# Two-layer graph network: masked cosine attention, normalised adjacency aggregation, row normalisation

A Trainium2 kernel in raw Bass, and a series of changes to it. Each change is traced through the code, then its result is given.

SP streams the 32 row groups of `adj` through two halves of `land`; Scalar casts each piece to bytes in `adj_bytes` and sums degrees, and PE transposes the bytes as words so that `adjT` can be read back as fp8. For each row group PE forms cosine scores from fp16 high and low parts, Vector masks them and takes the row maximum, Scalar applies the exponential, and PE transposes the result and multiplies it by `x_parts` into `ps_acc`. The loops run as a software pipeline: while row r attends, row r + 1 is scored and row r + 2 is cast. Then PE multiplies the adjacency by the scaled x into the four banks of `ps_e`, Vector and Scalar normalise each row, and a second layer applies the weights, the adjacency, a relu and a second normalisation. Counting semaphores between the five instruction streams order every hand-over.

## The inputs

The reference program's inputs, by name, type and shape:

~~~text
x: float32 [4096, 128]
adj: float32 [4096, 4096]
L0_gnn_t: float32 []
L0_gnn_alpha: float32 []
L0_gnn_beta: float32 []
L1_gnn_weights: float32 [128, 128]
~~~

## The kernel

This version passes the check below.

~~~python
from contextlib import ExitStack
import concourse.bass as bass
from concourse import mybir
ALU = mybir.AluOpType
ACT = mybir.ActivationFunctionType
AX = mybir.AxisListType
F32 = mybir.dt.float32
F16 = mybir.dt.float16
F8 = mybir.dt.float8e4
U8 = mybir.dt.uint8
U32 = mybir.dt.uint32
I32 = mybir.dt.int32
P = 128
K = 4
BANK = 512
BYTE_ONE = 64.0
BYTE_F8 = 2.0
XN_SCALE = 64.0
E_SCALE = 4096.0
X_SCALE = 4096.0
W_SCALE = 128.0
LN_EPS = 1e-5
MIN_NORM = 1e-8
LOWEST = -3.0e38
def two_layer_gnn(nc, x, adj, alpha, beta, weights, out):
    N, D = x.shape
    R = N // P
    B = R // K
    CH = 1024
    C = N // CH
    TC = CH // P
    H = N // BANK
    TH = BANK // P
    LAG = 3
    G = 4
    assert D == P and C == 4 and H == 8 and R == 32 and B == 8
    with ExitStack() as ctx:
        def sb(name, shape, dt):
            return ctx.enter_context(nc.sbuf_tensor(name, shape, dt))
        def psum(name, shape, dt):
            return ctx.enter_context(nc.psum_tensor(name, shape, dt))
        def sem(name):
            return ctx.enter_context(nc.semaphore(name))
        adjT = sb("adjT", [P, R, B, P], U32)
        land = sb("land", [P, 2, CH], F32)
        adj_bytes = sb("adj_bytes", [P, 2, N], U8)
        x_parts = sb("x_parts", [P, R, 2 * D], F16)
        xn_parts = sb("xn_parts", [P, 2, N], F16)
        xn_signed = sb("xn_signed", [P, 2, 2, P], F16)
        scores = sb("scores", [P, N], F32)
        u = sb("u", [P, R, D], F32)
        eT_parts = sb("eT_parts", [P, 4, 2, BANK], F16)
        ident = sb("ident", [P, P], F32)
        col = sb("col", [P, 29], F32)
        norm = sb("norm", [P, R], F32)
        deg = sb("deg", [P, C, R], F32)
        dis = sb("dis", [P, R], F32)
        dis_out = sb("dis_out", [P, R], F32)
        cmax = sb("cmax", [P, H], F32)
        csum = sb("csum", [P, C], F32)
        stats = sb("stats", [P, 6], F32)
        mv = sb("mv", [P, 2, 2], F32)
        def c(n):
            return col[:, n:n + 1]
        alpha_c, beta_c, e_alpha, sigma, u_scale, abs_beta = (c(n) for n in range(6))
        neg_max, total, r_total, gain = (c(n) for n in range(6, 10))
        attn_scale, x_up, dif_scale, w_up, w_down, eps_c = (c(n) for n in range(10, 16))
        great = col[:, 16:18]
        pow2 = col[:, 18:20]
        rpow2 = col[:, 20:22]
        std = col[:, 22:24]
        sign_beta, top = c(24), c(25)
        table_loads = [c(26), c(27), c(28)]
        rstd = sb("rstd", [P, 2], F32)
        norm_r = sb("norm_r", [P, R], F32)
        ps_s = psum("ps_s", [P, 2, BANK], F32)
        ps_e = psum("ps_e", [P, 4, BANK], F32)
        ps_acc = psum("ps_acc", [P, BANK], F32)
        ps_at = psum("ps_at", [P, BANK], F32)
        x_loaded = [sem(f"x_loaded{q}") for q in range(C)]
        small_loaded = sem("small_loaded")
        eps_set = sem("eps_set")
        w_loaded = sem("w_loaded")
        land_full = [sem("land_full0"), sem("land_full1")]
        x_again = [sem(f"x_again{q}") for q in range(C)]
        ident_zero = sem("ident_zero")
        ident_done = sem("ident_done")
        squares_done = sem("squares_done")
        norms2_done = sem("norms2_done")
        root_done = sem("root_done")
        dve_step = sem("dve_step")
        rnorm_done = sem("rnorm_done")
        xn_done = [sem(f"xn_done{q}") for q in range(C)]
        hi_scaled = sem("hi_scaled")
        xnt_turned = sem("xnt_turned")
        xnt_hi = sem("xnt_hi")
        xnt_lo = sem("xnt_lo")
        sign_done = sem("sign_done")
        signed = sem("signed")
        top_done = sem("top_done")
        great_done = sem("great_done")
        great_turned = sem("great_turned")
        great_diag = sem("great_diag")
        great_spread = sem("great_spread")
        scales_done = sem("scales_done")
        alpha_exp = sem("alpha_exp")
        sigma_done = sem("sigma_done")
        x_scaled = sem("x_scaled")
        x_hi = sem("x_hi")
        x_lo = sem("x_lo")
        u_init = sem("u_init")
        cast_done = sem("cast_done")
        adj_turned = sem("adj_turned")
        adj_stored = sem("adj_stored")
        s_done = sem("s_done")
        scores_done = sem("scores_done")
        max_done = sem("max_done")
        exp_done = sem("exp_done")
        e_turned = sem("e_turned")
        e_hi = sem("e_hi")
        e_lo = sem("e_lo")
        attn_part = sem("attn_part")
        u_half = sem("u_half")
        attn_read = sem("attn_read")
        total_done = sem("total_done")
        deg_done = sem("deg_done")
        deg_root = sem("deg_root")
        dis_done = sem("dis_done")
        y_done = sem("y_done")
        y_hi = sem("y_hi")
        y_lo = sem("y_lo")
        staged = sem("staged")
        rows_done = sem("rows_done")
        sums_read = sem("sums_read")
        hi_added = sem("hi_added")
        bn_done = sem("bn_done")
        var_done = sem("var_done")
        std_done = sem("std_done")
        rstd_done = sem("rstd_done")
        x1_done = sem("x1_done")
        x1_turned = sem("x1_turned")
        x1_kept = sem("x1_kept")
        out_done = sem("out_done")
        x1t_done = sem("x1t_done")
        xw_done = sem("xw_done")
        xw_hi = sem("xw_hi")
        xw_lo = sem("xw_lo")
        relu_done = sem("relu_done")
        out_stored = sem("out_stored")
        x_v = x.rearrange("(b p k) d -> p b (k d)", p=P, k=K)
        out_v = out.rearrange("(b p k) d -> b p (k d)", p=P, k=K)
        adj_v = adj.rearrange("(b p k) j -> b k p j", p=P, k=K)
        u_b = u[:, :, :].rearrange("p (b k) d -> p b (k d)", k=K)
        x_again_at = ([land[:, q, :].rearrange("p (r d) -> p r d", d=D) for q in range(2)]
                      + [adj_bytes[:, q, :].bitcast(F32).rearrange("p (r d) -> p r d", d=D) for q in range(2)])
        y_parts = xn_parts[:, :, :].rearrange("p a (r d) -> p r a d", d=D)
        x1t = scores[:, 0:2 * P].rearrange("p (a d) -> p a d", d=P)
        x1_now = scores[:, 2 * P:6 * P].rearrange("p (a d) -> p a d", d=P)
        wts = scores[:, 6 * P:7 * P]
        summed = scores[:, 7 * P:9 * P].rearrange("p (a d) -> p a d", d=P)
        xw_ps = [ps_acc, ps_at]
        wts_early = eT_parts[:, 0, 0, 0:2 * P].bitcast(F32)
        ones2 = eT_parts[0:2, 1, 1, 0:2 * P].bitcast(F32)
        mean = [mv[:, q, 0:1] for q in range(2)]
        var = [mv[:, q, 1:2] for q in range(2)]
        words = [adj_bytes[:, q, :].bitcast(F32) for q in range(2)]
        stage = [adj_bytes[:, q, :].bitcast(U32) for q in range(2)]
        stage8 = [adj_bytes[:, q, :].bitcast(F8).rearrange("p (b i k) -> p b i k", b=B, k=K) for q in range(2)]
        adjT8 = [adjT[:, r, :, :].rearrange("p b i -> p (b i)").bitcast(F8)
                 .rearrange("p (b i k) -> p b i k", b=B, k=K) for r in range(G)]
        adjT_rows = adjT[:, :, :, :].rearrange("p r b i -> p r (b i)")
        block = ctx.enter_context(nc.Block())
        @block.sync
        def _(sp):
            sp.dma_start(u_b[:, 0:2, :], x_v[:, 0:2, :]).then_inc(x_loaded[0], 16)
            sp.dma_start(alpha_c, alpha.rearrange("(a o) -> a o", o=1).to_broadcast([P, 1])).then_inc(small_loaded, 16)
            sp.dma_start(beta_c, beta.rearrange("(a o) -> a o", o=1).to_broadcast([P, 1])).then_inc(small_loaded, 16)
            for q in range(1, C):
                sp.dma_start(u_b[:, 2 * q:2 * q + 2, :], x_v[:, 2 * q:2 * q + 2, :]).then_inc(x_loaded[q], 16)
            sp.dma_start(wts_early, weights).then_inc(w_loaded, 16)
            def land_piece(b, k, i):
                sp.dma_start(land[:, i % 2, :], adj_v[b, k, :, i * CH:(i + 1) * CH]).then_inc(land_full[i % 2], 16)
            for k in range(K):
                for i in range(C):
                    if k * C + i >= 2:
                        sp.wait_ge(cast_done, k * C + (i - 1))
                    land_piece(0, k, i)
            with sp.Fori(1, B) as b:
                for k in range(K):
                    for i in range(C):
                        sp.wait_ge(cast_done, b * (K * C) + (k * C + i - 1))
                        land_piece(b, k, i)
            for q in range(C):
                if q < 2:
                    sp.wait_ge(cast_done, C * R - 1 + q)
                else:
                    sp.wait_ge(scores_done, (R - 3 + q) * H)
                    sp.wait_ge(adj_turned, (R - 3 + q) * 2)
                sp.dma_start(x_again_at[q].rearrange("p (b k) d -> p b (k d)", b=2),
                             x_v[:, 2 * q:2 * q + 2, :]).then_inc(x_again[q], 16)
            sp.wait_ge(e_turned, R * H)
            sp.dma_start(wts, weights).then_inc(w_loaded, 16)
            with sp.Fori(0, B) as b:
                sp.wait_ge(out_done, b * K + K)
                sp.dma_start(out_v[b], u_b[:, b, :]).then_inc(out_stored, 16)
            sp.wait_ge(out_stored, 16 * B)
        @block.gpsimd
        def _(pool):
            nc.gpsimd.memset(ones2, 1.0)
            nc.gpsimd.memset(ident[:, :], 0.0).then_inc(ident_zero, 1)
            pool.wait_ge(ident_zero, 1)
            nc.gpsimd.affine_select(out=ident[:, :], in_=ident[:, :], compare_op=ALU.not_equal, fill=1.0, base=0,
                                    pattern=[[-1, P]], channel_multiplier=1).then_inc(ident_done, 1)
            def unit_rows(q):
                pool.wait_ge(rnorm_done, q + 1)
                nc.gpsimd.tensor_tensor(
                    scores[:, q * CH:(q + 1) * CH].rearrange("p (r d) -> p r d", d=D), u[:, q * TC:(q + 1) * TC, :],
                    norm_r[:, q * TC:(q + 1) * TC].unsqueeze(2).to_broadcast([P, TC, D]),
                    ALU.mult).then_inc(xn_done[q], 1)
            def sign_block(r, q, first=False):
                if not first:
                    pool.wait_ge(s_done, r * H - H)
                nc.gpsimd.tensor_tensor(xn_signed[:, q, :, :], xn_parts[:, :, bass.ds(r * P, P)],
                                        sign_beta.unsqueeze(2).to_broadcast([P, 2, P]), ALU.mult).then_inc(signed, 1)
            unit_rows(1)
            unit_rows(3)
            pool.wait_ge(sign_done, 1)
            pool.wait_ge(xnt_lo, 1)
            sign_block(0, 0, first=True)
            sign_block(1, 1, first=True)
            pool.wait_ge(scales_done, 1)
            for q in range(C):
                x_q, x_both = u[:, q * TC:(q + 1) * TC, :], x_parts[:, q * TC:(q + 1) * TC, :]
                pool.wait_ge(xn_done[q], 1)
                nc.gpsimd.tensor_scalar(x_q, x_q, x_up, 1.0, ALU.mult, ALU.mult).then_inc(x_scaled, 1)
                pool.wait_ge(x_scaled, q + 1)
                nc.gpsimd.tensor_scalar(x_both[:, :, 0:D], x_q, 1.0, 1.0, ALU.mult, ALU.mult).then_inc(x_hi, 1)
                pool.wait_ge(x_hi, q + 1)
                nc.gpsimd.tensor_tensor(x_both[:, :, D:2 * D], x_q, x_both[:, :, 0:D], ALU.subtract).then_inc(x_lo, 1)
            pool.wait_ge(sigma_done, 1)
            for q in range(C):
                pool.wait_ge(x_lo, q + 1)
                v = u[:, q * TC:(q + 1) * TC, :].rearrange("p r d -> p (r d)")
                nc.gpsimd.tensor_scalar(v, v, u_scale, 1.0, ALU.mult, ALU.mult).then_inc(u_init, 1)
            with pool.Fori(2, R - 1, 2) as r:
                sign_block(r, 0)
                sign_block(r + 1, 1)
            pool.wait_ge(dis_done, 1)
            for q in range(C):
                pool.wait_ge(x_again[q], 16)
                y_q = x_again_at[q]
                nc.gpsimd.tensor_tensor(y_q, y_q, norm_r[:, q * TC:(q + 1) * TC].unsqueeze(2).to_broadcast([P, TC, D]),
                                        ALU.mult).then_inc(y_done, 1)
                pool.wait_ge(y_done, q + 1)
                pool.wait_ge(s_done, (R - 1) * H + 2 * q + 2)
                nc.gpsimd.tensor_scalar(y_parts[:, q * TC:(q + 1) * TC, 0, :], y_q, 1.0, 1.0,
                                        ALU.mult, ALU.mult).then_inc(y_hi, 1)
        @block.scalar
        def _(act):
            def squares(q):
                act.wait_ge(x_loaded[q], 16)
                nc.scalar.activation(scores[:, q * CH:(q + 1) * CH],
                                     u[:, q * TC:(q + 1) * TC, :].rearrange("p r d -> p (r d)"),
                                     ACT.Square).then_inc(squares_done, 1)
            def norm_root(q):
                act.wait_ge(norms2_done, q + 1)
                nc.scalar.activation(norm[:, q * TC:(q + 1) * TC], norm[:, q * TC:(q + 1) * TC], ACT.Sqrt,
                                     scale=1.0 / (XN_SCALE * XN_SCALE)).then_inc(root_done, 1)
            act.wait_ge(eps_set, 1)
            nc.scalar.activation(table_loads[0], eps_c, ACT.Sqrt)
            squares(0)
            squares(1)
            for q in range(C):
                norm_root(q)
                if q + 2 < C:
                    squares(q + 2)
            def cast(r, q, i):
                act.wait_ge(land_full[i % 2], r * 32 + 16 * (i // 2 + 1))
                nc.scalar.activation(adj_bytes[:, q, i * CH:(i + 1) * CH], land[:, i % 2, :], ACT.Copy,
                                     scale=BYTE_ONE, accum_out=deg[:, i, bass.ds(r, 1)]).then_inc(cast_done, 1)
            for g in range(H):
                act.wait_ge(xnt_turned, g + 1)
                nc.scalar.activation(xn_parts[:, 0, g * BANK:(g + 1) * BANK], ps_e[:, g % 4, :],
                                     ACT.Copy).then_inc(xnt_hi, 1)
                if g % 2 == 1:
                    cast(0, 0, g // 2)
            act.wait_ge(small_loaded, 32)
            nc.scalar.activation(e_alpha, alpha_c, ACT.Exp, scale=-1.0).then_inc(alpha_exp, 1)
            act.wait_ge(scales_done, 1)
            for q in range(C - 1):
                cast(1, 1, q)
            def exps(r, i):
                if i == 0:
                    act.wait_ge(max_done, r + 1)
                nc.scalar.activation(scores[:, i * CH:(i + 1) * CH], scores[:, i * CH:(i + 1) * CH], ACT.Exp,
                                     bias=neg_max, scale=abs_beta, accum_out=csum[:, i:i + 1]).then_inc(exp_done, 1)
            def e_high(r, h, start):
                act.wait_ge(e_turned, r * H + (h + 1))
                if not (start and h < 4):
                    act.wait_ge(attn_part, r * H + (h - 3))
                nc.scalar.activation(eT_parts[:, h % 4, 0, :], ps_e[:, h % 4, :], ACT.Copy,
                                     scale=E_SCALE).then_inc(e_hi, 1)
            CASTS = (3, 4, 6, 7)
            def row(r, q, start=False):
                exps(r, 0)
                exps(r, 1)
                if start:
                    cast(1, 1, C - 1)
                for h in range(H):
                    e_high(r, h, start)
                    if h == 1:
                        exps(r, 2)
                    if h == 2:
                        exps(r, 3)
                    if h in CASTS:
                        cast(r + 2, q, CASTS.index(h))
            def late_row(r, q):
                exps(r, 0)
                exps(r, 1)
                for h in range(H):
                    e_high(r, h, False)
                    if h == 1:
                        exps(r, 2)
                    if h == 2:
                        exps(r, 3)
                    if r == R - 2 and h == 3:
                        act.wait_ge(deg_done, 1)
                        nc.scalar.activation(dis[:, :], dis[:, :], ACT.Sqrt).then_inc(deg_root, 1)
                    if h == H - 2:
                        nc.scalar.activation(table_loads[1 + q], eps_c, ACT.Sqrt if q else ACT.Exp)
            row(0, 0, start=True)
            row(1, 1)
            with act.Fori(2, R - 3, 2) as r:
                row(r, 0)
                row(r + 1, 1)
            late_row(R - 2, 0)
            late_row(R - 1, 1)
            def root(r, q, base):
                act.wait_ge(var_done, r + (base + 1))
                nc.scalar.activation(std[:, q:q + 1], var[q], ACT.Sqrt, bias=eps_c).then_inc(std_done, 1)
            def turned_out(r, n):
                act.wait_ge(x1_done, r + 1)
                nc.scalar.activation(u[:, r, :], x1_now[:, n, :], ACT.Copy).then_inc(x1_kept, 1)
                act.wait_ge(x1_turned, r + 1)
                nc.scalar.activation(x1t[:, n % 2, :], ps_s[:, n % 2, 0:P], ACT.Copy).then_inc(x1t_done, 1)
            def xw_high(r, n):
                act.wait_ge(xw_done, r + 1)
                nc.scalar.activation(x_parts[:, r, 0:D], xw_ps[n % 2][:, 0:P], ACT.Copy,
                                     scale=w_up).then_inc(xw_hi, 1)
            def step(r, n, lag):
                if lag >= 5:
                    xw_high(r - 5, (n + 3) % G)
                if lag >= 4:
                    turned_out(r - 4, n)
                root(r, n % 2, 0)
            for r in range(2 * G):
                step(r, r % G, r)
            with act.Fori(2 * G, R - G + 1, G) as r:
                for n in range(G):
                    step(r + n, n, 5)
            for r in range(R - G, R):
                xw_high(r - 1, (r - 1) % G)
                turned_out(r, r % G)
            xw_high(R - 1, (R - 1) % G)
            def sum_high(r, n):
                act.wait_ge(rows_done, r + (R + 1))
                nc.scalar.activation(summed[:, n % 2, :], ps_e[:, n, 0:D], ACT.Copy, scale=w_down).then_inc(hi_scaled, 1)
            sum_high(0, 0)
            for r in range(1, G):
                sum_high(r, r)
                root(r - 1, (r - 1) % 2, R)
            with act.Fori(G, R - G + 1, G) as r:
                for n in range(G):
                    sum_high(r + n, n)
                    root(r + (n - 1), (n + 1) % 2, R)
            root(R - 1, 1, R)
        @block.vector
        def _(dve):
            steps = [0]
            def link(ins):
                steps[0] += 1
                ins.then_inc(dve_step, 1)
                dve.wait_ge(dve_step, steps[0])
            nc.vector.memset(eps_c, LN_EPS).then_inc(eps_set, 1)
            nc.vector.memset(top, 0.0).then_inc(xw_lo, 2)
            dve.wait_ge(small_loaded, 32)
            link(nc.vector.tensor_scalar(sign_beta, beta_c, 0.0, 2.0, ALU.is_ge, ALU.mult))
            link(nc.vector.tensor_scalar(sign_beta, sign_beta, -1.0, None, ALU.add))
            nc.vector.tensor_scalar(abs_beta, beta_c, sign_beta, None, ALU.mult).then_inc(sign_done, 1)
            def norms2(q):
                dve.wait_ge(squares_done, q + 1)
                link(nc.vector.tensor_reduce(norm[:, q * TC:(q + 1) * TC],
                                             scores[:, q * CH:(q + 1) * CH].rearrange("p (r d) -> p r d", d=D),
                                             AX.X, ALU.add))
                nc.vector.tensor_scalar(norm[:, q * TC:(q + 1) * TC], norm[:, q * TC:(q + 1) * TC],
                                        MIN_NORM * MIN_NORM, None, ALU.max).then_inc(norms2_done, 1)
            def rnorm(q):
                dve.wait_ge(root_done, q + 1)
                nc.vector.reciprocal(norm_r[:, q * TC:(q + 1) * TC], norm[:, q * TC:(q + 1) * TC]).then_inc(rnorm_done, 1)
            def unit_rows(q):
                dve.wait_ge(rnorm_done, q + 1)
                nc.vector.tensor_tensor(
                    scores[:, q * CH:(q + 1) * CH].rearrange("p (r d) -> p r d", d=D), u[:, q * TC:(q + 1) * TC, :],
                    norm_r[:, q * TC:(q + 1) * TC].unsqueeze(2).to_broadcast([P, TC, D]),
                    ALU.mult).then_inc(xn_done[q], 1)
            def xnt_low(g):
                dve.wait_ge(xnt_hi, g + 1)
                nc.vector.tensor_tensor(xn_parts[:, 1, g * BANK:(g + 1) * BANK], ps_e[:, g % 4, :],
                                        xn_parts[:, 0, g * BANK:(g + 1) * BANK], ALU.subtract).then_inc(xnt_lo, 1)
            norms2(0)
            norms2(1)
            rnorm(0)
            rnorm(1)
            unit_rows(0)
            norms2(2)
            norms2(3)
            rnorm(2)
            unit_rows(2)
            rnorm(3)
            xnt_low(0)
            xnt_low(1)
            dve.wait_ge(w_loaded, 16)
            link(nc.vector.tensor_reduce(great[:, 1:2], wts_early, AX.X, ALU.max, apply_absolute_value=True))
            nc.vector.tensor_reduce(great[:, 0:1], norm[:, :], AX.X, ALU.max).then_inc(great_done, 1)
            xnt_low(2)
            xnt_low(3)
            dve.wait_ge(great_turned, 1)
            link(nc.vector.tensor_reduce(top[0:2, :], ps_at[0:2, 0:P], AX.X, ALU.max))
            nc.vector.tensor_scalar(pow2[0:2, :], ident[0:2, 0:2], top[0:2, :], None,
                                    ALU.mult).then_inc(great_diag, 1)
            xnt_low(4)
            xnt_low(5)
            dve.wait_ge(great_spread, 1)
            link(nc.vector.tensor_scalar(pow2, ps_at[:, 2 * P:2 * P + 2], 1e-30, 1e30, ALU.max, ALU.min))
            link(nc.vector.tensor_scalar(pow2.bitcast(I32), pow2.bitcast(I32), 0x7F800000, None, ALU.bitwise_and))
            link(nc.vector.reciprocal(rpow2, pow2))
            nc.vector.tensor_scalar(x_up, rpow2[:, 0:1], X_SCALE / XN_SCALE, None, ALU.mult).then_inc(scales_done, 1)
            dve.wait_ge(scales_done, 1)
            xnt_low(6)
            xnt_low(7)
            def store_adj(r, g):
                dve.wait_ge(adj_turned, 2 * r + (g + 1))
                nc.vector.tensor_copy(adjT_rows[:, r, g * BANK:(g + 1) * BANK],
                                      ps_at[:, :].bitcast(U32)).then_inc(adj_stored, 1)
            def mask(r, q, h, start=False):
                dve.wait_ge(s_done, r * H + (h + 1))
                if not start:
                    dve.wait_ge(e_turned, r * H + (h + 1 - H))
                dve.wait_ge(cast_done, r * C + (h // 2 + 1))
                o = h * BANK
                nc.vector.tensor_tensor_reduce(
                    scores[:, o:o + BANK].rearrange("p (k q) -> p k q", k=K),
                    ps_s[:, h % 2, :].rearrange("p (k q) -> p k q", k=K),
                    adj_bytes[:, q, o:o + BANK].rearrange("p (q k) -> p k q", k=K),
                    1.0 / (XN_SCALE * XN_SCALE * BYTE_ONE), LOWEST, ALU.mult, ALU.max, cmax[:, h:h + 1]
                ).wait_op(sign_done, 1, "sem-ge").then_inc(scores_done, 1)
            def row_max(r):
                dve.wait_ge(scores_done, r * H + H)
                nc.vector.tensor_reduce(top, cmax[:, :], AX.X, ALU.max, negate=True).then_inc(top_done, 1)
                dve.wait_ge(top_done, r + 1)
                nc.vector.tensor_scalar(neg_max, top, abs_beta, None, ALU.mult).then_inc(max_done, 1)
            def e_low(r, h):
                dve.wait_ge(e_hi, r * H + (h + 1))
                nc.vector.scalar_tensor_tensor(eT_parts[:, h % 4, 1, :], ps_e[:, h % 4, :], E_SCALE,
                                               eT_parts[:, h % 4, 0, :], ALU.mult, ALU.subtract).then_inc(e_lo, 1)
            def attn_add(r):
                dve.wait_ge(attn_part, r * H + H)
                dve.wait_ge(total_done, 3 * r + 3)
                nc.vector.scalar_tensor_tensor(u[:, r, :], ps_acc[:, 0:D], gain, u[:, r, :],
                                               ALU.mult, ALU.add).then_inc(u_half, 1)
                dve.wait_ge(u_half, r + 1)
                nc.vector.scalar_tensor_tensor(u[:, r, :], ps_acc[:, D:2 * D], gain, u[:, r, :],
                                               ALU.mult, ALU.add).then_inc(attn_read, 1)
            def total_step(r, n):
                if n == 0:
                    dve.wait_ge(exp_done, r * C + C)
                    ins = nc.vector.tensor_reduce(total, csum[:, :], AX.X, ALU.add)
                elif n == 1:
                    dve.wait_ge(total_done, 3 * r + 1)
                    ins = nc.vector.reciprocal(r_total, total)
                else:
                    dve.wait_ge(total_done, 3 * r + 2)
                    ins = nc.vector.tensor_scalar(gain, r_total, attn_scale, None, ALU.mult)
                ins.then_inc(total_done, 1)
            store_adj(0, 0)
            for h in range(H):
                mask(0, 0, h, start=True)
                if h == 1:
                    store_adj(0, 1)
            row_max(0)
            dve.wait_ge(alpha_exp, 1)
            link(nc.vector.tensor_scalar(sigma, e_alpha, 1.0, None, ALU.add))
            link(nc.vector.reciprocal(sigma, sigma))
            nc.vector.tensor_scalar(u_scale, pow2[:, 0:1], sigma, -XN_SCALE / X_SCALE,
                                    ALU.mult, ALU.mult).then_inc(sigma_done, 1)
            link(nc.vector.tensor_scalar(w_up, rpow2[:, 1:2], W_SCALE, None, ALU.mult))
            link(nc.vector.tensor_scalar(w_down, pow2[:, 1:2], 1.0 / (W_SCALE * BYTE_F8), None, ALU.mult))
            link(nc.vector.tensor_scalar(dif_scale, pow2[:, 0:1], XN_SCALE / (X_SCALE * BYTE_F8), None, ALU.mult))
            link(nc.vector.tensor_scalar(attn_scale, pow2[:, 0:1], sigma, XN_SCALE / (X_SCALE * E_SCALE),
                                         ALU.mult, ALU.mult))
            def row(r, q, start=False, degrees=False):
                for h in range(H):
                    if degrees and h == 2:
                        dve.wait_ge(cast_done, C * R)
                        link(nc.vector.tensor_reduce(dis[:, :], deg[:, :, :].rearrange("p a r -> p r a"), AX.X, ALU.add))
                        nc.vector.tensor_scalar(dis[:, :], dis[:, :], 1.0 / BYTE_ONE, 1.0,
                                                ALU.mult, ALU.max).then_inc(deg_done, 1)
                    if degrees and h == 5:
                        dve.wait_ge(deg_root, 1)
                        link(nc.vector.reciprocal(dis[:, :], dis[:, :]))
                        nc.vector.tensor_scalar(norm_r[:, :], dis[:, :], x_up, None, ALU.mult).then_inc(dis_done, 1)
                        nc.vector.tensor_scalar(dis_out[:, :], dis[:, :], dif_scale, None, ALU.mult).then_inc(dis_done, 1)
                    if h == 2 and not start:
                        attn_add(r - 1)
                    mask(r + 1, 1 - q, h)
                    if h == H - 1:
                        row_max(r + 1)
                    if h in (0, 2):
                        store_adj(r + 1, h // 2)
                    e_low(r, h)
                    if 4 <= h <= 6:
                        total_step(r, h - 4)
            def stage_block(r, q):
                nc.vector.tensor_copy(stage[q], adjT_rows[:, r, :]).then_inc(staged, 1)
            def y_low(q):
                dve.wait_ge(y_hi, q + 1)
                nc.vector.tensor_tensor(y_parts[:, q * TC:(q + 1) * TC, 1, :], x_again_at[q],
                                        y_parts[:, q * TC:(q + 1) * TC, 0, :], ALU.subtract).then_inc(y_lo, 1)
            row(0, 0, start=True)
            dve.wait_ge(u_init, C)
            row(1, 1)
            with dve.Fori(2, R - 3, 2) as r:
                row(r, 0)
                row(r + 1, 1)
            row(R - 2, 0, degrees=True)
            y_low(0)
            y_low(1)
            for h in range(H):
                if h == 2:
                    attn_add(R - 2)
                if h == 5:
                    y_low(2)
                e_low(R - 1, h)
                if 4 <= h <= 6:
                    total_step(R - 1, h - 4)
            y_low(3)
            attn_add(R - 1)
            dve.wait_ge(y_lo, C)
            stage_block(G, 0)
            stage_block(G + 1, 1)
            dve.wait_ge(dis_done, 2)
            def spread(r, q, base):
                dve.wait_ge(relu_done if base else sums_read, r + 1)
                nc.vector.bn_stats(stats[:, :], u[:, r, :]).wait_op(sign_done, 1, "sem-ge").then_inc(bn_done, 1)
                dve.wait_ge(bn_done, r + (base + 1))
                nc.vector.bn_aggr(mv[:, q, :], stats[:, :]).wait_op(sign_done, 1, "sem-ge").then_inc(var_done, 1)
            def head0(r, n):
                nc.vector.scalar_tensor_tensor(u[:, r, :], ps_e[:, n, 0:D], dis_out[:, bass.ds(r, 1)], u[:, r, :],
                                               ALU.mult, ALU.add).then_inc(hi_added, 1)
                dve.wait_ge(hi_added, r + 1)
                nc.vector.scalar_tensor_tensor(u[:, r, :], ps_e[:, n, D:2 * D], dis_out[:, bass.ds(r, 1)], u[:, r, :],
                                               ALU.mult, ALU.add).then_inc(sums_read, 1)
                spread(r, n % 2, 0)
            def head1(r, n):
                dve.wait_ge(hi_scaled, r + 1)
                nc.vector.scalar_tensor_tensor(summed[:, n % 2, :], ps_e[:, n, D:2 * D], w_down, summed[:, n % 2, :],
                                               ALU.mult, ALU.add).then_inc(sums_read, 1)
                dve.wait_ge(sums_read, r + (R + 1))
                nc.vector.scalar_tensor_tensor(u[:, r, :], summed[:, n % 2, :], 0.0, u[:, r, :],
                                               ALU.max, ALU.add).then_inc(relu_done, 1)
                spread(r, n % 2, R)
            def normalise(r, n, base, wait=True):
                q = n % 2
                dve.wait_ge(std_done, r + (base + 1))
                nc.vector.reciprocal(rstd[:, q:q + 1], std[:, q:q + 1]).then_inc(rstd_done, 1)
                dve.wait_ge(rstd_done, r + (base + 1))
                if base == 0 and wait:
                    dve.wait_ge(x1_turned, r - 3)
                    dve.wait_ge(x1_kept, r - 3)
                nc.vector.tensor_scalar(x1_now[:, n, :] if base == 0 else u[:, r, :], u[:, r, :],
                                        mean[q], rstd[:, q:q + 1], ALU.subtract,
                                        ALU.mult).then_inc(x1_done if base == 0 else out_done, 1)
            def xw_low(r, n):
                dve.wait_ge(xw_hi, r + 1)
                nc.vector.scalar_tensor_tensor(x_parts[:, r, D:2 * D], xw_ps[n % 2][:, 0:P], w_up,
                                               x_parts[:, r, 0:D], ALU.mult, ALU.subtract).then_inc(xw_lo, 1)
            def step(r, n, lag, more=True):
                dve.wait_ge(rows_done, r + 1)
                if lag >= G and more:
                    stage_block(r + 2, n % 2)
                head0(r, n)
                if lag >= 5:
                    xw_low(r - 5, (n + 3) % G)
                if lag >= 1:
                    normalise(r - 1, (n + 3) % G, 0, lag >= 5)
            for r in range(2 * G):
                step(r, r % G, r)
            with dve.Fori(2 * G, R - 2 * G + 1, G) as r:
                for n in range(G):
                    step(r + n, n, 5)
            for r in range(R - G, R):
                step(r, r % G, 5, r + 2 < R)
                if r + 2 >= R:
                    stage_block(G + r + 2 - R, r % 2)
            normalise(R - 1, (R - 1) % G, 0)
            for r in range(R - 5, R):
                xw_low(r, r % G)
            dve.wait_ge(x1_kept, R)
            def last_step(r, n, more=True, stage_next=True):
                dve.wait_ge(rows_done, r + (R + 1))
                if stage_next:
                    stage_block(r + 2, n % 2)
                head1(r, n)
                if more:
                    normalise(r - 1, (n + 3) % G, R)
            for r in range(G):
                last_step(r, r, r >= 1, False)
            with dve.Fori(G, R - 2 * G + 1, G) as r:
                for n in range(G):
                    last_step(r + n, n)
            for r in range(R - G, R):
                last_step(r, r % G, True, r + 2 < R)
            normalise(R - 1, (R - 1) % G, R)
        @block.tensor
        def _(pe):
            pe.wait_ge(ident_done, 1)
            for g in range(H):
                pe.wait_ge(xn_done[g // 2], 1)
                if g >= 4:
                    pe.wait_ge(xnt_lo, g - 3)
                for n in range(TH):
                    t = TH * g + n
                    ins = nc.tensor.transpose(ps_e[:, g % 4, n * P:(n + 1) * P], scores[:, t * P:(t + 1) * P],
                                              ident[:, :])
                ins.then_inc(xnt_turned, 1)
                if g == 5:
                    pe.wait_ge(great_done, 1)
                    nc.tensor.transpose(ps_at[0:2, 0:P], great, ident[:, :]).then_inc(great_turned, 1)
                if g == 6:
                    pe.wait_ge(great_diag, 1)
                    nc.tensor.matmul(ps_at[:, 2 * P:2 * P + 2], ones2, pow2[0:2, :],
                                     start=True, stop=True).then_inc(great_spread, 1)
            def turn_adj(r, q, g, first=False):
                if first:
                    pe.wait_ge(scales_done, 1)
                pe.wait_ge(cast_done, r * C + (2 * g + 2))
                if not first:
                    pe.wait_ge(adj_stored, 2 * r + g)
                for n in range(TH):
                    b = TH * g + n
                    ins = nc.tensor.transpose(ps_at[:, n * P:(n + 1) * P], words[q][:, b * P:(b + 1) * P], ident[:, :])
                ins.then_inc(adj_turned, 1)
            def cosines(r, q, h, start=False):
                if start:
                    pe.wait_ge(xnt_lo, h + 1)
                if h == 0:
                    pe.wait_ge(signed, r + 1)
                if not (start and h < 2):
                    pe.wait_ge(scores_done, r * H + (h - 1))
                o = h * BANK
                for part, other in ((0, 0), (0, 1), (1, 0)):
                    ins = nc.tensor.matmul(ps_s[:, h % 2, :], xn_signed[:, q, part, :], xn_parts[:, other, o:o + BANK],
                                           start=(part == 0 and other == 0), stop=(part == 1))
                ins.then_inc(s_done, 1)
            def turn_e(r, h, start=False):
                if h % 2 == 0:
                    pe.wait_ge(exp_done, r * C + (h // 2 + 1))
                if not (start and h < 4):
                    pe.wait_ge(e_lo, r * H + (h - 3))
                for n in range(TH):
                    t = TH * h + n
                    ins = nc.tensor.transpose(ps_e[:, h % 4, n * P:(n + 1) * P], scores[:, t * P:(t + 1) * P],
                                              ident[:, :])
                ins.then_inc(e_turned, 1)
            def attend(r, h, start=False):
                pe.wait_ge(e_lo, r * H + (h + 1))
                if h == 0 and not start:
                    pe.wait_ge(attn_read, r)
                if start and h % 2 == 0:
                    pe.wait_ge(x_lo, h // 2 + 1)
                for n in range(TH):
                    t = TH * h + n
                    nc.tensor.matmul(ps_acc[:, 0:2 * D], eT_parts[:, h % 4, 0, n * P:(n + 1) * P], x_parts[:, t, :],
                                     start=(t == 0), stop=(t == R - 1), skip_group_check=True)
                    ins = nc.tensor.matmul(ps_acc[:, 0:D], eT_parts[:, h % 4, 1, n * P:(n + 1) * P],
                                           x_parts[:, t, 0:D], start=False, stop=(t == R - 1), skip_group_check=True)
                ins.then_inc(attn_part, 1)
            def row(r, q, start=False, left=2):
                for h in range(H):
                    turn_e(r, h, start)
                    if left and h in (0, 2):
                        turn_adj(r + 1, 1 - q, h // 2)
                    if h >= LAG:
                        attend(r, h - LAG, start)
                    elif h == 1 and not start:
                        attend(r - 1, H - 1)
                    if left and 1 <= h < H - 1:
                        cosines(r + 1, 1 - q, h + 1)
                for h in range(H - LAG, H - 1):
                    attend(r, h, start)
                    if left > 1:
                        cosines(r + 2, q, h - (H - LAG))
            turn_adj(0, 0, 0, first=True)
            for h in range(H):
                cosines(0, 0, h, start=True)
                if h == 1:
                    turn_adj(0, 0, 1)
            cosines(1, 1, 0)
            cosines(1, 1, 1)
            row(0, 0, start=True)
            row(1, 1)
            with pe.Fori(2, R - 3, 2) as r:
                row(r, 0)
                row(r + 1, 1)
            row(R - 2, 0, left=1)
            row(R - 1, 1, left=0)
            attend(R - 1, H - 1)
            def add_tile(n, lhs, t, y):
                b, k = t // K, t % K
                return nc.tensor.matmul(ps_e[:, n, 0:2 * D], lhs[:, b, :, k], y[t],
                                        start=(t == 0), stop=(t == R - 1))
            def turn_x1(r, n):
                pe.wait_ge(x1_done, r + 1)
                nc.tensor.transpose(ps_s[:, n % 2, 0:P], x1_now[:, n, :], ident[:, :]).then_inc(x1_turned, 1)
            def x1_w(r, n):
                pe.wait_ge(x1t_done, r + 1)
                pe.wait_ge(xw_lo, r + 1)
                nc.tensor.matmul(xw_ps[n % 2][:, 0:P], x1t[:, n % 2, :], wts, start=True, stop=True).then_inc(xw_done, 1)
            def whole_row(r, n, y, layer):
                pe.wait_ge(staged, r + (layer * (R - G) - G + 1))
                pe.wait_ge(sums_read, r + (layer * R + 1 - G))
                for t in range(R):
                    ins = add_tile(n, stage8[n % 2], t, y)
                    if t == 0:
                        ins.wait_op(ident_done, 1, "sem-ge")
                    if layer == 0 and t == R // 2:
                        turn_x1(r - G, n)
                ins.then_inc(rows_done, 1)
                if layer == 0:
                    x1_w(r - G, n)
            y_tiles = [y_parts[:, t, :, :] for t in range(R)]
            xw_tiles = [x_parts[:, t, :] for t in range(R)]
            pe.wait_ge(e_lo, R * H)
            for r in range(G):
                for t in range(R):
                    if r == 0 and t % TC == 0:
                        pe.wait_ge(y_lo, t // TC + 1)
                    ins = add_tile(r, adjT8[r], t, y_tiles)
                ins.then_inc(rows_done, 1)
            pe.wait_ge(w_loaded, 32)
            with pe.Fori(G, R - G + 1, G) as r:
                for n in range(G):
                    whole_row(r + n, n, y_tiles, 0)
            def first_tiles(r, moments):
                for t in range(R - 2 * G):
                    if r == 0 and t == 0:
                        pe.wait_ge(xw_lo, R - 2 * G + 2)
                    if t == 0:
                        pe.wait_ge(sums_read, R - G + r + 1)
                    add_tile(r, adjT8[r], t, xw_tiles)
                    if t in moments:
                        work, n = moments[t]
                        work(R - G + n, n)
            def last_tiles(r):
                for t in range(R - 2 * G, R):
                    pe.wait_ge(xw_lo, t + 1 + 2)
                    ins = add_tile(r, adjT8[r], t, xw_tiles)
                ins.then_inc(rows_done, 1)
            first_tiles(0, {2: (turn_x1, 0), 16: (x1_w, 0), 18: (turn_x1, 1)})
            first_tiles(1, {2: (x1_w, 1), 4: (turn_x1, 2), 11: (x1_w, 2), 13: (turn_x1, 3), 20: (x1_w, 3)})
            last_tiles(0)
            last_tiles(1)
            for r in range(2, G):
                first_tiles(r, {})
                last_tiles(r)
            with pe.Fori(G, R - G + 1, G) as r:
                for n in range(G):
                    whole_row(r + n, n, xw_tiles, 1)
_INS = ["x", "adj", "L0_gnn_alpha", "L0_gnn_beta", "L1_gnn_weights"]
def kernel(**inputs):
    import numpy as _np
    import concourse.bacc as _bacc
    from concourse import mybir as _mybir
    from concourse.bass_utils import run_bass_kernel_spmd as _run
    nc = _bacc.Bacc("TRN2", target_bir_lowering=False, num_devices=1, dynamic_dma_scratch_size=1024)
    arrays, args = {}, []
    for name in _INS:
        a = _np.ascontiguousarray(inputs[name])
        arrays[f"in_{name}"] = a
        args.append(nc.dram_tensor(f"in_{name}", a.shape, _mybir.dt.from_np(a.dtype), kind="ExternalInput").ap())
    res = nc.dram_tensor("out_0", (4096, 128), _mybir.dt.float32, kind="ExternalOutput").ap()
    two_layer_gnn(nc, *args, res)
    r = _run(nc, [arrays], core_ids=[0])
    return r.results[0]["out_0"]
~~~

## The check

Each version is built for the chip and then run in the instruction-level simulator with its race detector on. The run must end, and the outputs must be finite and agree with the reference within bounds. A version can fail by a data race (a PSUM bank conflict among them), a semaphore race, a deadlock, NaN or inf, wrong values, a read of memory that it has not written, or a refusal by the build. The simulator fills memory that was never written with NaN and refuses most reads of bytes that still belong to an earlier tile.

## Change 1, to the kernel above

~~~diff
--- before.py
+++ after.py
@@ -31,6 +31,7 @@
     TC = CH // P
     H = N // BANK
     TH = BANK // P
+    WARM = 30
     LAG = 3
     G = 4
     assert D == P and C == 4 and H == 8 and R == 32 and B == 8
@@ -262,6 +263,12 @@
                 nc.scalar.activation(scores[:, q * CH:(q + 1) * CH],
                                      u[:, q * TC:(q + 1) * TC, :].rearrange("p r d -> p (r d)"),
                                      ACT.Square).then_inc(squares_done, 1)
+            def block_squares(q):
+                act.wait_ge(x_loaded[q], 16)
+                for r in range(q * TC, (q + 1) * TC):
+                    ins = nc.scalar.activation(scores[:, r * P:(r + 1) * P], u[:, r, :], ACT.Square,
+                                               accum_out=norm[:, r:r + 1])
+                ins.then_inc(squares_done, 1)
             def norm_root(q):
                 act.wait_ge(norms2_done, q + 1)
                 nc.scalar.activation(norm[:, q * TC:(q + 1) * TC], norm[:, q * TC:(q + 1) * TC], ACT.Sqrt,
@@ -270,10 +277,12 @@
             nc.scalar.activation(table_loads[0], eps_c, ACT.Sqrt)
             squares(0)
             squares(1)
-            for q in range(C):
-                norm_root(q)
-                if q + 2 < C:
-                    squares(q + 2)
+            norm_root(0)
+            block_squares(2)
+            norm_root(1)
+            block_squares(3)
+            norm_root(2)
+            norm_root(3)
             def cast(r, q, i):
                 act.wait_ge(land_full[i % 2], r * 32 + 16 * (i // 2 + 1))
                 nc.scalar.activation(adj_bytes[:, q, i * CH:(i + 1) * CH], land[:, i % 2, :], ACT.Copy,
@@ -389,9 +398,10 @@
             nc.vector.tensor_scalar(abs_beta, beta_c, sign_beta, None, ALU.mult).then_inc(sign_done, 1)
             def norms2(q):
                 dve.wait_ge(squares_done, q + 1)
-                link(nc.vector.tensor_reduce(norm[:, q * TC:(q + 1) * TC],
-                                             scores[:, q * CH:(q + 1) * CH].rearrange("p (r d) -> p r d", d=D),
-                                             AX.X, ALU.add))
+                if q < 2:
+                    link(nc.vector.tensor_reduce(norm[:, q * TC:(q + 1) * TC],
+                                                 scores[:, q * CH:(q + 1) * CH].rearrange("p (r d) -> p r d", d=D),
+                                                 AX.X, ALU.add))
                 nc.vector.tensor_scalar(norm[:, q * TC:(q + 1) * TC], norm[:, q * TC:(q + 1) * TC],
                                         MIN_NORM * MIN_NORM, None, ALU.max).then_inc(norms2_done, 1)
             def rnorm(q):
@@ -410,9 +420,9 @@
             norms2(0)
             norms2(1)
             rnorm(0)
-            rnorm(1)
             unit_rows(0)
             norms2(2)
+            rnorm(1)
             norms2(3)
             rnorm(2)
             unit_rows(2)
~~~

The change computes the squared norms of the last two quarters of x with per-block Square activations that sum through accum_out, drops the matching reductions in norms2, and moves rnorm(1) after norms2(2). Two things are to be checked: whether the single squares_done increment covers all eight norm columns of its quarter, and whether the reordered waits on norms2_done, root_done and rnorm_done can all be met.

`block_squares(q)` issues eight Square activations, and activation r sums its block into `norm[:, r:r + 1]`: columns 16 to 23 for quarter 2, 24 to 31 for quarter 3. Only the eighth carries `ins.then_inc(squares_done, 1)`. The Trainium skill ("PSUM — Partial Sum Buffer") gives ScalarE a strict FIFO queue, so the other seven sums lie ahead of that increment. `squares_done` still climbs to 4, and `norms2(2)` and `norms2(3)` wait for 3 and 4 before their in-place maximum reads the columns.

Scalar's order is `norm_root(0)`, `block_squares(2)`, `norm_root(1)`, `block_squares(3)`, `norm_root(2)`, `norm_root(3)`. The first two roots need `norms2_done` 1 and 2, which Vector posts before its first `root_done` wait. From there `norms2(2)` needs only `block_squares(2)`, `rnorm(1)` needs `norm_root(1)`, and `norms2(3)` needs `block_squares(3)`. Roots 2 and 3 need `norms2_done` 3 and 4, and Vector queues `norms2(2)` and `norms2(3)` ahead of `rnorm(2)` and `rnorm(3)`. `rnorm_done` still rises in quarter order, so Pool's waits for 2 and 4 admit quarters 1 and 3. Every wait is met.

Verdict: it passes the check.

Result: the version passed the check.

## Change 2, to the kernel above

~~~diff
--- before.py
+++ after.py
@@ -82,7 +82,7 @@
         eps_set = sem("eps_set")
         w_loaded = sem("w_loaded")
         land_full = [sem("land_full0"), sem("land_full1")]
-        x_again = [sem(f"x_again{q}") for q in range(C)]
+        x_again = [sem("x_again0"), sem("x_again1")]
         ident_zero = sem("ident_zero")
         ident_done = sem("ident_done")
         squares_done = sem("squares_done")
@@ -151,8 +151,7 @@
         out_v = out.rearrange("(b p k) d -> b p (k d)", p=P, k=K)
         adj_v = adj.rearrange("(b p k) j -> b k p j", p=P, k=K)
         u_b = u[:, :, :].rearrange("p (b k) d -> p b (k d)", k=K)
-        x_again_at = ([land[:, q, :].rearrange("p (r d) -> p r d", d=D) for q in range(2)]
-                      + [adj_bytes[:, q, :].bitcast(F32).rearrange("p (r d) -> p r d", d=D) for q in range(2)])
+        x2 = land[:, :, :].rearrange("p h (r d) -> p h r d", d=D)
         y_parts = xn_parts[:, :, :].rearrange("p a (r d) -> p r a d", d=D)
         x1t = scores[:, 0:2 * P].rearrange("p (a d) -> p a d", d=P)
         x1_now = scores[:, 2 * P:6 * P].rearrange("p (a d) -> p a d", d=P)
@@ -194,10 +193,9 @@
                 if q < 2:
                     sp.wait_ge(cast_done, C * R - 1 + q)
                 else:
-                    sp.wait_ge(scores_done, (R - 3 + q) * H)
-                    sp.wait_ge(adj_turned, (R - 3 + q) * 2)
-                sp.dma_start(x_again_at[q].rearrange("p (b k) d -> p b (k d)", b=2),
-                             x_v[:, 2 * q:2 * q + 2, :]).then_inc(x_again[q], 16)
+                    sp.wait_ge(y_lo, q - 1)
+                sp.dma_start(land[:, q % 2, :].rearrange("p (b x) -> p b x", b=2),
+                             x_v[:, 2 * q:2 * q + 2, :]).then_inc(x_again[q % 2], 16)
             sp.wait_ge(e_turned, R * H)
             sp.dma_start(wts, weights).then_inc(w_loaded, 16)
             with sp.Fori(0, B) as b:
@@ -247,8 +245,8 @@
                 sign_block(r + 1, 1)
             pool.wait_ge(dis_done, 1)
             for q in range(C):
-                pool.wait_ge(x_again[q], 16)
-                y_q = x_again_at[q]
+                pool.wait_ge(x_again[q % 2], 16 * (q // 2 + 1))
+                y_q = x2[:, q % 2, :, :]
                 nc.gpsimd.tensor_tensor(y_q, y_q, norm_r[:, q * TC:(q + 1) * TC].unsqueeze(2).to_broadcast([P, TC, D]),
                                         ALU.mult).then_inc(y_done, 1)
                 pool.wait_ge(y_done, q + 1)
@@ -304,8 +302,6 @@
             def row(r, q, start=False):
                 exps(r, 0)
                 exps(r, 1)
-                if start:
-                    cast(1, 1, C - 1)
                 for h in range(H):
                     e_high(r, h, start)
                     if h == 1:
@@ -323,11 +319,10 @@
                         exps(r, 2)
                     if h == 2:
                         exps(r, 3)
-                    if r == R - 2 and h == 3:
-                        act.wait_ge(deg_done, 1)
-                        nc.scalar.activation(dis[:, :], dis[:, :], ACT.Sqrt).then_inc(deg_root, 1)
-                    if h == H - 2:
-                        nc.scalar.activation(table_loads[1 + q], eps_c, ACT.Sqrt if q else ACT.Exp)
+                        if r == R - 2:
+                            act.wait_ge(deg_done, 1)
+                            nc.scalar.activation(dis[:, :], dis[:, :], ACT.Sqrt).then_inc(deg_root, 1)
+                nc.scalar.activation(table_loads[1 + q], eps_c, ACT.Sqrt if q else ACT.Exp)
             row(0, 0, start=True)
             row(1, 1)
             with act.Fori(2, R - 3, 2) as r:
@@ -524,7 +519,7 @@
                 nc.vector.tensor_copy(stage[q], adjT_rows[:, r, :]).then_inc(staged, 1)
             def y_low(q):
                 dve.wait_ge(y_hi, q + 1)
-                nc.vector.tensor_tensor(y_parts[:, q * TC:(q + 1) * TC, 1, :], x_again_at[q],
+                nc.vector.tensor_tensor(y_parts[:, q * TC:(q + 1) * TC, 1, :], x2[:, q % 2, :, :],
                                         y_parts[:, q * TC:(q + 1) * TC, 0, :], ALU.subtract).then_inc(y_lo, 1)
             row(0, 0, start=True)
             dve.wait_ge(u_init, C)
@@ -533,21 +528,17 @@
                 row(r, 0)
                 row(r + 1, 1)
             row(R - 2, 0, degrees=True)
-            y_low(0)
-            y_low(1)
             for h in range(H):
                 if h == 2:
                     attn_add(R - 2)
-                if h == 5:
-                    y_low(2)
                 e_low(R - 1, h)
+                if 1 <= h <= 4:
+                    y_low(h - 1)
                 if 4 <= h <= 6:
                     total_step(R - 1, h - 4)
-            y_low(3)
+                if h >= 6:
+                    stage_block(G + h - 6, h - 6)
             attn_add(R - 1)
-            dve.wait_ge(y_lo, C)
-            stage_block(G, 0)
-            stage_block(G + 1, 1)
             dve.wait_ge(dis_done, 2)
             def spread(r, q, base):
                 dve.wait_ge(relu_done if base else sums_read, r + 1)
@@ -752,9 +743,11 @@
                 for n in range(G):
                     whole_row(r + n, n, y_tiles, 0)
             def first_tiles(r, moments):
-                for t in range(R - 2 * G):
+                for t in range(R - G):
                     if r == 0 and t == 0:
                         pe.wait_ge(xw_lo, R - 2 * G + 2)
+                    if r == 0 and t >= R - 2 * G:
+                        pe.wait_ge(xw_lo, t + 1 + 2)
                     if t == 0:
                         pe.wait_ge(sums_read, R - G + r + 1)
                     add_tile(r, adjT8[r], t, xw_tiles)
@@ -762,12 +755,12 @@
                         work, n = moments[t]
                         work(R - G + n, n)
             def last_tiles(r):
-                for t in range(R - 2 * G, R):
+                for t in range(R - G, R):
                     pe.wait_ge(xw_lo, t + 1 + 2)
                     ins = add_tile(r, adjT8[r], t, xw_tiles)
                 ins.then_inc(rows_done, 1)
-            first_tiles(0, {2: (turn_x1, 0), 16: (x1_w, 0), 18: (turn_x1, 1)})
-            first_tiles(1, {2: (x1_w, 1), 4: (turn_x1, 2), 11: (x1_w, 2), 13: (turn_x1, 3), 20: (x1_w, 3)})
+            first_tiles(0, {4: (turn_x1, 0), 10: (x1_w, 0), 12: (turn_x1, 1), 18: (x1_w, 1), 22: (turn_x1, 2)})
+            first_tiles(1, {2: (x1_w, 2), 6: (turn_x1, 3), 12: (x1_w, 3)})
             last_tiles(0)
             last_tiles(1)
             for r in range(2, G):
~~~

The change reloads x through the two halves of land, removes cast(1, 1, C - 1) from row, and retimes the degree root, y_low, stage_block and the second-layer tiles. Two things are to be checked: whether cast_done reaches every count its waiters need with the data they expect, and whether each land half has been fully read before y_lo admits its second load.

Row 0 brings `cast_done` to 4, one cast after each odd `g`. The loop `for q in range(C - 1):` adds three casts of row 1, making 7. With the line in `row` gone, Scalar's next cast is `cast(2, 0, 0)`, queued after `e_high(0, 3)`.

In PE's `row(0, 0)` the step h = 2 issues `turn_e(0, 2)`, which lifts `e_turned` to 3, and then `turn_adj(1, 1, 1)`, whose `pe.wait_ge(cast_done, r * C + (2 * g + 2))` asks for 8. Scalar passes `exps(0, 3)` and stops in `e_high(0, 3)`, which asks for `e_turned` 4. That increment belongs to `turn_e(0, 3)`, behind PE's wait; the eighth cast is behind Scalar's. The circle is closed.

The same omission leaves the total at 127, short of `dve.wait_ge(cast_done, C * R)`, but that wait belongs to row 30 and row 0 stops first. The `land` halves are ordered: `y_low(0)` and `y_low(1)` follow Pool's last reads through `y_hi`, and SP reloads at `y_lo` 1 and 2. The program stops long before that.

Verdict: it deadlocks.

Result: the version deadlocked.

~~~text
DeadlockException: Deadlock detected!
simulate(): machine quiescent with 10 timeline(s) still parked — deadlock:
  Core 0: ACT waits for PE, PE waits for ACT.
  The program has branches, so an instruction said to be still to come may never run.
  Core 0: ACT is stuck at I-427 (Activation, kernel.py:299): e_turned (Sem147) is 3 and must be >= 4. PE I-2446 (Matmult, kernel.py:663) would add 1, but comes 11 instructions after I-2434, where PE is stuck; 44 more instructions would add to it.
  Core 0: PE is stuck at I-2434 (EventSemaphore, just before kernel.py:642): cast_done (Sem140) is 7 and must be >= 8. ACT I-429 (Activation, kernel.py:277) would add 1, but comes 1 instruction after I-427, where ACT is stuck; 15 more instructions would add to it.
[cut]
~~~

## Change 3, on top of change 1

~~~diff
--- before.py
+++ after.py
@@ -544,9 +544,9 @@
                 row(r + 1, 1)
             row(R - 2, 0, degrees=True)
             y_low(0)
-            y_low(1)
             for h in range(H):
                 if h == 2:
+                    y_low(1)
                     attn_add(R - 2)
                 if h == 5:
                     y_low(2)
@@ -634,6 +634,8 @@
         @block.tensor
         def _(pe):
             pe.wait_ge(ident_done, 1)
+            for _ in range(WARM):
+                nc.tensor.matmul(ps_acc[:, 0:P], ident[:, :], ident[:, :], start=True, stop=True)
             for g in range(H):
                 pe.wait_ge(xn_done[g // 2], 1)
                 if g >= 4:
~~~

The change issues WARM identity matmuls into ps_acc at the start of the tensor stream and moves y_low(1) into the last attention row, ahead of attn_add(R - 2). Two things are to be checked: whether every later use of ps_acc starts its sum afresh before anything reads it, and whether y_low(1) at its new place can complete without waiting on work queued behind it.

The 30 warm matmuls write `ps_acc[:, 0:P]` with `start=True` once `ident_done` is posted. The next writer of that bank is `attend(0, 0)`, whose first matmul covers columns 0 to 255 with `start=(t == 0)`. By the Trainium skill ("PSUM — Partial Sum Buffer"), such a matmul clears the written bits of the whole bank and overwrites, and matmuls complete in program order. The companion matmul on `0:D` then adds to fresh data. Each later row restarts at t = 0, and `x1_w` also uses `start=True`. The first reader, `attn_add(0)`, waits for `attn_part` 8. No warm value reaches a sum.

`y_low(1)` waits for `y_hi` 2. Pool needs `dis_done` 1, posted by Vector in `row(R - 2, 0, degrees=True)` at h = 5; `x_again[0]` and `x_again[1]`, loaded once `cast_done` is 127 and 128; and `s_done` 252. Vector itself waited for `cast_done` 128 and, at its last mask of that row, `s_done` 256. Nothing in this chain is queued behind `y_low(1)`, and `y_lo` still counts quarters 0, 1, 2, 3 in order.

Verdict: it passes the check.

Result: the version passed the check.

## Change 4, on top of change 3

~~~diff
--- before.py
+++ after.py
@@ -729,7 +729,7 @@
             attend(R - 1, H - 1)
             def add_tile(n, lhs, t, y):
                 b, k = t // K, t % K
-                return nc.tensor.matmul(ps_e[:, n, 0:2 * D], lhs[:, b, :, k], y[t],
+                return nc.tensor.matmul(ps_e[:, n, 0:2 * D], lhs[:, b, :, k], y[:, t, :],
                                         start=(t == 0), stop=(t == R - 1))
             def turn_x1(r, n):
                 pe.wait_ge(x1_done, r + 1)
@@ -750,44 +750,37 @@
                 ins.then_inc(rows_done, 1)
                 if layer == 0:
                     x1_w(r - G, n)
-            y_tiles = [y_parts[:, t, :, :] for t in range(R)]
-            xw_tiles = [x_parts[:, t, :] for t in range(R)]
             pe.wait_ge(e_lo, R * H)
-            for r in range(G):
-                for t in range(R):
-                    if r == 0 and t % TC == 0:
-                        pe.wait_ge(y_lo, t // TC + 1)
-                    ins = add_tile(r, adjT8[r], t, y_tiles)
-                ins.then_inc(rows_done, 1)
+            for t in range(R):
+                if t % TC == 0:
+                    pe.wait_ge(y_lo, t // TC + 1)
+                for r in range(G):
+                    ins = add_tile(r, adjT8[r], t, y_parts)
+                    if t == R - 1:
+                        ins.then_inc(rows_done, 1)
             pe.wait_ge(w_loaded, 32)
             with pe.Fori(G, R - G + 1, G) as r:
                 for n in range(G):
-                    whole_row(r + n, n, y_tiles, 0)
-            def first_tiles(r, moments):
-                for t in range(R - 2 * G):
-                    if r == 0 and t == 0:
-                        pe.wait_ge(xw_lo, R - 2 * G + 2)
+                    whole_row(r + n, n, y_parts, 0)
+            for t in range(R):
+                if t == 0:
+                    pe.wait_ge(xw_lo, R - G - 1 + 2)
+                if t >= R - G - 1:
+                    pe.wait_ge(xw_lo, t + 1 + 2)
+                for r in range(G):
                     if t == 0:
                         pe.wait_ge(sums_read, R - G + r + 1)
-                    add_tile(r, adjT8[r], t, xw_tiles)
-                    if t in moments:
-                        work, n = moments[t]
-                        work(R - G + n, n)
-            def last_tiles(r):
-                for t in range(R - 2 * G, R):
-                    pe.wait_ge(xw_lo, t + 1 + 2)
-                    ins = add_tile(r, adjT8[r], t, xw_tiles)
-                ins.then_inc(rows_done, 1)
-            first_tiles(0, {2: (turn_x1, 0), 16: (x1_w, 0), 18: (turn_x1, 1)})
-            first_tiles(1, {2: (x1_w, 1), 4: (turn_x1, 2), 11: (x1_w, 2), 13: (turn_x1, 3), 20: (x1_w, 3)})
-            last_tiles(0)
-            last_tiles(1)
-            for r in range(2, G):
-                first_tiles(r, {})
-                last_tiles(r)
+                    ins = add_tile(r, adjT8[r], t, x_parts)
+                    if t == R - 1:
+                        ins.then_inc(rows_done, 1)
+                for n in range(G):
+                    if t == 2 * n + 3:
+                        turn_x1(R - G + n, n)
+                    if t == 2 * n + 4:
+                        x1_w(R - G + n, n)
             with pe.Fori(G, R - G + 1, G) as r:
                 for n in range(G):
-                    whole_row(r + n, n, xw_tiles, 1)
+                    whole_row(r + n, n, x_parts, 1)
 _INS = ["x", "adj", "L0_gnn_alpha", "L0_gnn_beta", "L1_gnn_weights"]
 def kernel(**inputs):
     import numpy as _np
~~~

The change runs the first four rows of each layer tile by tile, with four sums open in ps_e, and indexes y_parts and x_parts directly inside add_tile. Two things are to be checked: whether the four open sums stay independent until their rows_done increments, and whether the new places of turn_x1 and x1_w let every xw_lo wait be met before its x_parts tile is read.

`ps_e` is `[P, 4, BANK]` in fp32, so each index n is 2 KiB, one bank, and the PSUM tensors of 2, 4, 1 and 1 banks fill all eight. `add_tile` for row r writes only `ps_e[:, r, 0:2 * D]`. By the Trainium skill ("PSUM — Partial Sum Buffer") a starting matmul clears written bits in its own bank alone, so the four starts at t = 0 do not disturb one another. The interleaved `turn_x1` writes `ps_s` and `x1_w` writes `ps_acc` or `ps_at`. At t = 31 the rows post `rows_done` in order, each on its closing matmul.

`xw_low(t)` lifts `xw_lo` to t + 3. The wait at t = 0 is 29, covering tiles 0 to 26, whose `x1_w` ran inside `whole_row`. Tiles 27 to 31 wait for 30 to 34. `x1_w(27)` was issued by `whole_row(31)`, and `x1_w(28)` to `x1_w(31)` follow tiles 4, 6, 8 and 10. Each of these needs `x1t_done` from a `turn_x1` one tile earlier and `xw_lo` 29 to 32, from `xw_low(26)` to `xw_low(29)`, whose products precede it on PE. All are issued by t = 10, before the wait at t = 27.

Verdict: it passes the check.

Result: the version passed the check.
